# A change to a kernel

A Trainium2 kernel in raw Bass. Each change is traced through the code before it is run; then its result is given, and at the end why.

## The inputs

The reference program's inputs, by name, type and shape:

~~~text
L0_attn_x: float32 [8, 1024, 256]
L0_attn_W_in: float32 [256, 1024]
L0_attn_W_conv: float32 [512, 3]
L0_attn_W_x: float32 [512, 48]
L0_attn_W_dt: float32 [16, 512]
L0_attn_b_dt: float32 [512]
L0_attn_A_log: float32 [512, 16]
L0_attn_D_param: float32 [512]
L0_attn_W_out: float32 [512, 256]
L0_ffn_router_w: float32 [8, 256]
L0_ffn_wg: float32 [8, 256, 1024]
L0_ffn_wu: float32 [8, 256, 1024]
L0_ffn_wd: float32 [8, 1024, 256]
~~~

## The kernel

This version passes the check below. Parts that the changes do not touch are left out, as marked.

~~~python
from contextlib import ExitStack
import concourse.bass as bass
from concourse import mybir
F32 = mybir.dt.float32
F32R = mybir.dt.float32r
BF16 = mybir.dt.bfloat16
F16 = mybir.dt.float16
I32 = mybir.dt.int32
U32 = mybir.dt.uint32
U16 = mybir.dt.uint16
ACT = mybir.ActivationFunctionType
ALU = mybir.AluOpType
AX = mybir.AxisListType
P = 128
BATCH, SEQ, DM = 8, 1024, 256
TOK = BATCH * SEQ
DI, NST, RANK = 512, 16, 16
XD = RANK + 2 * NST
CL = 512
CHUNKS = TOK // CL
DT = DI // P
LT = CL // P
KD = DM // P
TILES = TOK // P
TG, TI = 4, TOK // P // 4
EPS = 1e-5
HIGH_BITS = -1 << 12
EXP_AND_LOG = "natural_log_exp_and_others"
NE, FF = 8, 1024
CAP = max(1, int(1.25 * TOK / NE))
LB = 2
N_TAPS = 3
GATE = [f"r{t}" for t in range(DT)]
FRONT = ["xd", "ud0", "ud1", "cT"] + [f"d{t}" for t in range(DT)]
RAW = [f"u{t}" for t in range(DT)]
# ... lines 36 to 45 stand in the diff
           "lg": (0, 57, 57, 61, 62)}
READ_AT = {"r0": 3, "r1": 5, "C0": 4, "C1": 11, "r2": 9, "r3": 14, "xd": 25, "cT": 27, "u0": 37, "d0": 29, "d1": 34,
           "d2": 37, "d3": 40, "u1": 45, "ud0": 48, "u2": 54, "xt0": 52, "xt1": 54, "ud1": 57, "u3": 63, "lg": 63}
BEFORE_TURN = ('C0', 'cT', 'd0', 'o1', 'r0', 'r3', 'u3', 'ud0', 'ud1')
O_BLOCKS = ((2, 3), (0, 1))
SLOTS = NST * DT
SUM_LATE_AT = 24
SEED_AT, ACC_READ_AT = (7, 9), (7, 9)
SILU_AT, EXP_AT, LN_AT, NORM_AT, GATE_AT = 19, (42, 46), (49, 50), (40, 44, 45, 47), {5: 1, 6: 0}
SMALL_AT, ADD_AT, DU_AT = 9, 15, 15
DBU = [n % 3 for n in range(NST - 1)] + [1]
DBU_BACK = [next(k for k in range(1, NST) if DBU[(n - k) % NST] == DBU[n]) for n in range(NST)]
CARRY_ORDER = [n - DBU_BACK[n] for n in range(3, NST)] + [(n - DBU_BACK[n]) % NST for n in range(3)]
CARRY_HELD = NST - 2
FIRST_DECAY_AT = 59
BG = 2
GROUPS = NST // BG
LEAD_FILLS = 12
LEAD_READS = 0
FIRST = [f"v{t}" for t in range(DT)]
FIRST_FILL_AT = {"v0": (0, 0, 0, 0, 0, 0, 2), "v1": (1, 0, 0, 0, 1, 2, 3), "v2": (0, 2, 2, 3, 3, 4, 5), "v3": (1, 5,
                 6, 6, 8, 8, 9), "r0": (0, 6, 11), "r1": (0, 11, 13), "r2": (1, 12, 14), "r3": (0, 16, 16), "xd":
# ... lines 68 to 74 stand in the diff
    def __init__(self, c, parity, main, front, raw, close):
        self.c, self.parity, self.other = c, parity, 1 - parity
        self.main, self.front, self.raw, self.close = main, front, raw, close
        self.last = close and not main
        first = isinstance(c, int) and c == 0
        fill_at = {**FILL_AT, **FIRST_FILL_AT} if first else FILL_AT
        self.fill_at = dict(sorted(fill_at.items(), key=lambda x: x[1][1]))
        self.read_at = {**READ_AT, **FIRST_READ_AT} if first else READ_AT
        self.silu_at = FIRST_SILU_AT if first else SILU_AT
        self.exp_at, self.ln_at = (FIRST_EXP_AT, FIRST_LN_AT) if first else (EXP_AT, LN_AT)
        self.soft_order = sorted(self.exp_at + self.ln_at)
        self.fills = [n for n in self.fill_at if n in GATE and main or n in FRONT and front or n in RAW and raw
                      or n in (CLOSE_LAST if self.last else CLOSE) and close or n in FIRST]
    def base(self):
        first = LEAD_FILLS + len(FIRST) + len(GATE) + len(FRONT) + len(RAW)
        if not isinstance(self.c, int) or 1 <= self.c < CHUNKS - 1:
            return self.c * len(FILL_AT) + (first - len(FILL_AT))
        if self.c < 1:
            return LEAD_FILLS
        last = first + len(FILL_AT) * (CHUNKS - 2) - len(RAW)
        return last + (len(GATE) + len(CLOSE) if self.c == CHUNKS else 0)
    def nth_full(self, name):
        return self.base() + sorted(self.fills, key=lambda x: (self.fill_at[x][-1], x not in BEFORE_TURN)).index(name)
    def base_read(self):
        k = len(VECTOR_READ)
        if not isinstance(self.c, int):
            first = LEAD_READS + len(FIRST) + len(GATE) + len(FRONT) + len(RAW)
            return self.c * (len(FILL_AT) - k) + (first - len(FILL_AT) + k)
        return self.base() - (LEAD_FILLS - LEAD_READS) - max(0, self.c - 1) * k
    def nth_read(self, name):
        read = [x for x in self.fills if x not in VECTOR_READ]
        return self.base_read() + sorted(read, key=lambda x: self.read_at[x]).index(name)
    def wait_bank(self, pe, name, ring_read, rows_summed, scanned):
        same = [x for x in self.fills if self.fill_at[x][0] == self.fill_at[name][0]]
        k = same.index(name)
        if k and same[k - 1] in VECTOR_READ:
            pe.wait_ge(rows_summed, self.c * LT - (LB if same[k - 1] == "o0" else 0))
        else:
            wait_over(pe, ring_read, self.nth_read(same[k - 1]) + 1 if k else self.base_read())
        late = [x for x in same if self.fill_at[x][1] > EARLY_SLOT]
        if self.main and self.fill_at[name][0] == EARLY_BANK and late and name == late[0]:
            pe.wait_ge(scanned, self.c * SLOTS + EARLY_SLOT + 1)
    def early_bank_free(self):
        used = [x for x in self.fills if self.fill_at[x][0] == EARLY_BANK and x in self.read_at
                and self.read_at[x] <= EARLY_AT]
        return self.nth_read(max(used, key=lambda x: self.read_at[x])) + 1 if used else self.base_read()
    def da_bank_free(self, slot):
        return self.c * SLOTS + slot - (3 if slot == EARLY_SLOT + 2 else 1)
    def state_before(self, n, back):
        if n >= back:
            return (self.c * NST + (n - back), n - back, self.parity) if self.main else None
        before_ran = self.close
        return (self.c * NST + (n - back), n - back + NST, self.other) if before_ran else None
def over_chunks(eng, emit):
    emit(Stage(0, 0, True, True, True, False))
    for c in range(1, CHUNKS - 3):
        emit(Stage(c, c % 2, True, True, True, True))
    emit(Stage(CHUNKS - 3, 1, True, True, True, True))
    emit(Stage(CHUNKS - 2, 0, True, True, False, True))
    emit(Stage(CHUNKS - 1, 1, True, False, False, True))
    emit(Stage(CHUNKS, 0, False, False, False, True))
def wait_over(eng, semaphore, value):
    if not isinstance(value, int) or value > 0:
        eng.wait_ge(semaphore, value)
def attention(nc, a, dram, k, logits, ident):
    with ExitStack() as ctx:
# ... lines 141 to 168 left out
        yacc = [sb(f"yacc{i}", [P, LB, DI]) for i in range(2)]
# ... lines 170 to 197 left out
        acc_bank = [ctx.enter_context(nc.psum_tensor(f"acc{i}", [P, DT, P], F32)) for i in range(LB)]
# ... lines 199 to 220 left out
        ring_full = sem("ring_full")
        ring_read = sem("ring_read")
# ... lines 223 to 230 left out
        da_ready = sem("da_ready")
# ... lines 232 to 246 left out
        rows_measured = sem("rows_measured")
# ... lines 248 to 250 left out
        shift_ready = sem("shift_ready")
# ... lines 252 to 270 left out
        LEAD = ["e0", "e1", "e2", "e3", "xd", "ud0", "d0", "d1", "d2", "d3", "cT", "ud1"]
        acc_flat = [acc[:].rearrange("p t q -> p (t q)") for acc in acc_bank]
        lead_bank = {"e0": acc_flat[0], "e1": acc_flat[1], "e2": hd_bank, "e3": w2_bank, "xd": gen_bank[0],
                     "ud0": gen_bank[1], "d0": da_bank[0], "d1": da_bank[1], "d2": acc_flat[0], "d3": acc_flat[1],
                     "cT": hd_bank, "ud1": w2_bank}
# ... lines 276 to 282 left out
        def _(sp):
# ... lines 284 to 305 left out
            def chunk(s):
# ... lines 307 to 315 left out
                if s.main and s.front:
                    r3_full, next_column = value(s.nth_full("r3") + 1), value(c * HALF_PADDED + (HALF_PADDED + 1 + parity))
                if s.front:
                    xd_read = value(s.nth_read("xd") + 1)
                if s.close:
                    shifted = value(c)
                for g in range(GROUPS):
# ... lines 323 to 335 left out
                    if g == 6 and s.main:
                        if s.close:
                            sp.wait_ge(shift_ready, shifted)
# ... lines 339 to 352 left out
        def _(pool):
# ... lines 354 to 361 left out
            def chunk(s):
                c, parity, other = s.c, s.parity, s.other
                for n in range(NST):
                    if n in GATE_AT and s.close and not s.last:
                        half = GATE_AT[n]
                        if half == 1:
                            pool.wait_ge(gate_ready, c)
                            pool.wait_ge(acc_read, c * LB)
# ... lines 370 to 374 left out
                    if n == SMALL_AT and s.close and not s.last:
# ... lines 376 to 382 left out
                        nc.gpsimd.tensor_tensor(shift[:], minus_mean[:], rstd[:], ALU.mult).then_inc(shift_ready, 1)
# ... lines 384 to 429 left out
            def scale_last(h):
                rows = slice(O_BLOCKS[h][0], O_BLOCKS[h][0] + LB)
                before = CHUNKS - 1
                pool.wait_ge(moments_ready, before * LT + (h + 1) * LB)
# ... lines 434 to 440 left out
                nc.gpsimd.tensor_tensor(shift[:, rows], minus_mean[:, rows], rstd[:, rows], ALU.mult
                                        ).then_inc(shift_ready, 1)
# ... lines 443 to 446 left out
        def _(act):
# ... lines 448 to 465 left out
                half = slice(h * (DT // 2), (h + 1) * (DT // 2))
                for t in range(h * (DT // 2), (h + 1) * (DT // 2)):
                    act.wait_ge(lead_relu, t + 1)
                    nc.scalar.activation(tmp[:, t, :], lead_bank[f"d{t}"][:], ACT.Abs, bias=b_dt[:, t:t + 1]
                                         ).then_inc(lead_abs, 1)
                act.wait_ge(lead_abs, (h + 1) * (DT // 2))
                nc.scalar.activation(tmp[:, half, :], tmp[:, half, :], ACT.Exp, scale=-1.0).then_inc(soft_step, 1)
                act.wait_ge(soft_step, 2 * h + 1)
                nc.scalar.activation(tmp[:, half, :], tmp[:, half, :], ACT.Ln, bias=1.0).then_inc(soft_step, 1)
            act.wait_ge(ring_full, LEAD.index("ud1") + 1)
            nc.scalar.activation(yacc[0][:, 1, :], lead_bank["ud1"][:], ACT.Copy).then_inc(lead_evicted, 1)
            act.wait_ge(a_step, 2)
            def read_fill(s, name):
                c, other = s.c, s.other
                bank = gen_bank[s.fill_at[name][0]]
                act.wait_ge(ring_full, s.nth_full(name) + 1)
                what, j = name.rstrip("0123"), int(name[-1]) if name[-1].isdigit() else 0
                if what in ("u", "v"):
                    if j == 0:
                        act.wait_ge(u_ready, c + 2 if what == "u" else 1)
                    last = nc.scalar.activation(u_raw[:, j, :], bank[:], ACT.Copy)
                elif what == "r":
                    if j == 0:
                        act.wait_ge(delta_ready, c + 1)
                    last = nc.scalar.activation(tmp[:, j, :], bank[:], ACT.Copy)
                elif what == "xd":
                    act.wait_ge(b_stored, c * 16 + 16)
                    last = nc.scalar.activation(xdT[:], bank[0:XD, :], ACT.Copy)
                elif what == "ud":
                    last = nc.scalar.activation(yacc[other][:, j, :], bank[:], ACT.Copy)
                elif what == "cT":
                    if s.close:
                        act.wait_ge(summed, c * (NST * LB))
                        act.wait_ge(scaled, c * (NST * LB))
                    last = nc.scalar.activation(c_tok[other][:], bank[:, 0:LT * XD].rearrange(
                        "p (l n) -> p l n", l=LT), ACT.Copy)
                elif what == "d":
                    if j == 0:
                        act.wait_ge(gate_ready, c + 1)
                    nc.scalar.activation(tmp[:, j, :], bank[:], ACT.Abs, bias=b_dt[:, j:j + 1])
                    last = nc.scalar.activation(delta[other][:, j, :], bank[:], ACT.Relu, bias=b_dt[:, j:j + 1])
                elif what == "C":
                    last = nc.scalar.activation(yT[:, :, j * P:(j + 1) * P], bank[:].rearrange(
                        "p (t q) -> p t q", t=DT), ACT.Copy)
                elif what == "xt":
                    last = nc.scalar.activation(x1T[:, j, :], bank[:], ACT.Copy)
                else:
                    dst = logits[:, bass.ds((c - 1) * (LT * NE), LT * NE)]
                    last = nc.scalar.activation(dst, bank[:, 0:LT * NE], ACT.Copy)
                last.then_inc(ring_read, 1)
            def scale_state(state, i):
                index, n, parity = state
                act.wait_ge(w2_ready, index * LB + (i + 1))
                if not isinstance(index, int) or index >= 2:
                    act.wait_ge(acc_added, index * LB + (i - 3))
                nc.scalar.activation(hTC[(2 * n + i) % 4][:], w2_bank[:], ACT.Copy,
                                     scale=c_tok[parity][:, LB + i, RANK + NST + n:RANK + NST + n + 1]
                                     ).then_inc(scaled, 1)
            def chunk(s):
                c, parity, other = s.c, s.parity, s.other
                for slot in range(SLOTS):
                    n, t = slot // DT, slot % DT
                    if s.main:
                        if slot == 0:
                            act.wait_ge(delta_ready, c + 1)
                        if slot != EARLY_SLOT:
# ... lines 532 to 545 stand in the diff
                        nc.scalar.activation(yT[:, :, (LB + i) * P:(LB + i + 1) * P], acc_bank[i][:], ACT.Copy
                                             ).then_inc(acc_read, 1)
                    for name in s.fills:
                        if s.read_at.get(name) == slot:
                            read_fill(s, name)
                    if s.last and slot == READ_AT["C1"]:
                        act.wait_ge(top_shifted, 1)
                        nc.scalar.activation(tops["exps"], tops["shifted"], ACT.Exp).then_inc(top_exp, 1)
                    if slot == EARLY_AT and s.main:
                        en, et = EARLY_SLOT // DT, EARLY_SLOT % DT
                        wait_over(act, ring_read, s.early_bank_free())
                        nc.scalar.activation(gen_bank[EARLY_BANK][:], delta[parity][:, et, :], ACT.Exp,
                                             scale=a_neg[:, et, en:en + 1]).then_inc(da_ready, 1)
                    if slot == s.silu_at and s.main:
                        act.wait_ge(ring_read, s.nth_read("r3") + 1)
                        if s.front:
                            act.wait_ge(du_ready, c + 1)
                            act.wait_ge(seeded, c * LB + LB)
                            nc.scalar.activation(u[:], u_raw[:], ACT.Silu).then_inc(u_ready, 1)
                        wait_over(act, gated, c * 2)
                        nc.scalar.activation(gate[:], tmp[:], ACT.Silu).then_inc(gate_ready, 1)
                        nc.scalar.preload_act_table_set(EXP_AND_LOG)
                    if slot in s.exp_at and s.front:
                        h = s.exp_at.index(slot)
                        if h == 0:
                            act.wait_ge(ring_read, s.nth_read("d3") + 1)
                        half = slice(h * (DT // 2), (h + 1) * (DT // 2))
                        nc.scalar.activation(tmp[:, half, :], tmp[:, half, :], ACT.Exp, scale=-1.0
                                             ).then_inc(soft_step, 1)
                    if slot in s.ln_at and s.front:
                        h = s.ln_at.index(slot)
                        act.wait_ge(soft_step, c * 4 + (5 + s.soft_order.index(s.exp_at[h])))
                        half = slice(h * (DT // 2), (h + 1) * (DT // 2))
                        nc.scalar.activation(tmp[:, half, :], tmp[:, half, :], ACT.Ln, bias=1.0
                                             ).then_inc(soft_step, 1)
                    if slot == FIRST_DECAY_AT and s.front and parity == 0:
                        act.wait_ge(first_scaled, c // 2 + 1)
                        nc.scalar.activation(first_da[:], first_arg[:], ACT.Exp).then_inc(first_decay, 1)
                    if slot in NORM_AT and s.close and not s.last:
                        l = NORM_AT.index(slot)
                        if l == 0:
                            act.wait_ge(shift_ready, c)
                            wait_over(act, x1_stored, c * 32 - 32)
                        nc.scalar.activation(x1[:, l, :], resid[:, l, :], ACT.Identity, bias=shift[:, l:l + 1],
                                             scale=rstd[:, l:l + 1]).then_inc(x1_ready, 1)
            def close_last(h):
                first = O_BLOCKS[h][0]
                act.wait_ge(shift_ready, CHUNKS - 1 + h + 1)
                if h == 0:
                    act.wait_ge(x1_stored, (CHUNKS - 1) * 32)
                for l in O_BLOCKS[h]:
                    nc.scalar.activation(x1[:, l, :], resid[:, l, :], ACT.Identity, bias=shift[:, l:l + 1],
                                         scale=rstd[:, l:l + 1]).then_inc(x1_ready, 1)
                act.wait_ge(closing_turned, h + 1)
                nc.scalar.activation(x1T[:, :, first * P:(first + LB) * P], da_bank[h][:].rearrange(
                    "p (k q) -> p k q", k=KD), ACT.Copy).then_inc(closing_copied, 1)
            over_chunks(act, chunk)
            for h in range(len(O_BLOCKS)):
                close_last(h)
            act.wait_ge(closing_routed, 1)
            nc.scalar.activation(logits[:, (CHUNKS - 1) * LT * NE:CHUNKS * LT * NE], w2_bank[:, 0:LT * NE], ACT.Copy
                                 ).then_inc(ring_read, 1)
        @block.vector
        def _(dve):
            dve.wait_ge(consts_set, N_CONSTS)
# ... lines 611 to 617 left out
            nc.vector.tensor_tensor(k["earlier"][:], k["same_rows"][:], behind[:], ALU.mult).then_inc(table_step, 1)
# ... lines 619 to 639 left out
            dve.wait_ge(ring_full, LEAD.index("xd") + 1)
            nc.vector.tensor_copy(xdT[:], lead_bank["xd"][0:XD, :]).then_inc(lead_copied, 1)
# ... lines 642 to 645 left out
            dve.wait_ge(ring_full, LEAD.index("cT") + 1)
            nc.vector.tensor_copy(c_tok[0][:], lead_bank["cT"][:, 0:LT * XD].rearrange("p (l n) -> p l n", l=LT)
# ... lines 648 to 665 left out
            def add_state(s, state, l):
                index, n, parity = state
                dve.wait_ge(hd_ready, index * LB + (l + 1))
                if n == 0 and index == 0:
                    dve.wait_ge(lead_evicted, DT + 2)
                    dve.wait_ge(lead_copied, 2)
                elif n == 0:
                    dve.wait_ge(ring_read, s.base_read())
                else:
                    dve.wait_ge(summed, index * LB + (l - 1))
                nc.vector.scalar_tensor_tensor(
                    out=yacc[parity][:, l, :], in0=hd_bank[:],
                    scalar=c_tok[parity][:, l, RANK + NST + n:RANK + NST + n + 1],
                    in1=yacc[parity][:, l, :], op0=ALU.mult, op1=ALU.add).then_inc(summed, 1)
# ... lines 680 to 682 left out
                dve.wait_ge(ring_full, s.nth_full(name) + 1)
                wait_over(dve, x1_ready, c * LT - LT)
                for l in O_BLOCKS[int(name[1])]:
                    nc.vector.tensor_tensor(resid[:, l, :], gen_bank[s.fill_at[name][0]][:, l % 2 * DM:(l % 2 + 1) * DM],
                                            x_rows[:, l, :], ALU.add).then_inc(rows_summed, 1)
            def measure_rows(s, name):
                dve.wait_ge(rows_summed, s.c * LT - (LB if name == "o0" else 0))
                for l in O_BLOCKS[int(name[1])]:
                    nc.vector.bn_stats(stats[:, l, :], resid[:, l, :]).then_inc(rows_measured, 1)
            def aggregate_rows(s, name):
                for l in O_BLOCKS[int(name[1])]:
                    nc.vector.bn_aggr(mean_var[:, l, :], stats[:, l, :]).then_inc(moments_ready, 1)
            chain = [0]
            def link(*several):
                for ins in several:
                    chain[0] += 1
                    ins.then_inc(top_step, 1)
                dve.wait_ge(top_step, chain[0])
            def close_last(s):
                v, c = nc.vector, s.c
                scores = logits[:, 0:EARLY * NE].rearrange("p (t e) -> p t e", e=NE)
                dve.wait_ge(ring_read, Stage(CHUNKS - 1, 1, True, False, False, True).nth_read("lg") + 1)
                link(v.tensor_reduce(tops["row_max"], scores, AX.X, ALU.max))
                v.tensor_tensor(tops["shifted"], scores, tops["row_max"].to_broadcast([P, EARLY, NE]), ALU.subtract
                                ).then_inc(top_shifted, 1)
                dve.wait_ge(gate_ready, c)
                dve.wait_ge(acc_read, c * LB)
                late = slice(LB * P, LT * P)
                v.tensor_tensor(yT[:, :, late], yT[:, :, late], gate[:, :, late], ALU.mult).then_inc(gated, 1)
                dve.wait_ge(ring_read, s.nth_read("C1") + 1)
                early = slice(0, LB * P)
                v.tensor_tensor(yT[:, :, early], yT[:, :, early], gate[:, :, early], ALU.mult).then_inc(gated, 1)
                first_choice(v, link, tops, EARLY, k["first_wins"][:], scores)
                sum_rows(s, "o0")
                measure_rows(s, "o0")
                dve.wait_ge(rows_measured, c * LT - LB)
                dve.wait_ge(shift_ready, c - 1)
                aggregate_rows(s, "o0")
                dve.wait_ge(top_exp, 1)
                left_over(v, link, tops)
                sum_rows(s, "o1")
                measure_rows(s, "o1")
                dve.wait_ge(rows_measured, c * LT)
                aggregate_rows(s, "o1")
                second_choice(v, link, tops, EARLY, k["first_wins"][:])
                link(v.tensor_tensor(k["fw"][:, :, :, 0:TI - 1].rearrange("p g e i -> p i g e"),
                                     by_group(tops["equal"]), by_group(tops["key"]), ALU.add))
            def chunk(s):
                c, parity = s.c, s.parity
                for slot in range(SLOTS):
                    n, t = slot // DT, slot % DT
                    if s.main:
                        dve.wait_ge(da_ready, c * 64 + DA_ORDER.index(slot) + 1)
                        if t == 0:
                            if parity == 0:
                                dve.wait_ge(dbu_ready, c * NST + n + 1)
                            else:
                                dve.wait_ge(folded, (c - 1) // 2 * NST + n + 1)
                            done = n - DBU_BACK[n]
                            if done >= 0 or s.close:
                                dve.wait_ge(w2_ready, c * (NST * LB) + LB * done + LB)
                            if done >= 0 and parity == 0:
                                dve.wait_ge(carried, c * (NST // 2) + CARRY_ORDER.index(done) + 1)
                            if done < 0 and parity == 1:
                                dve.wait_ge(carried, c * (NST // 2) + (CARRY_ORDER.index(done + NST) + 1 - NST // 2))
# ... lines 748 to 755 stand in the diff
                        if s.close and not s.last:
                            sum_rows(s, "o0")
                            measure_rows(s, "o0")
                        if s.main:
                            add_state(s, s.state_before(n, 1), 1)
                        if s.close and not s.last:
                            dve.wait_ge(rows_measured, c * LT - LB)
                            wait_over(dve, shift_ready, c - 1)
                            aggregate_rows(s, "o0")
                    if slot == SUM_LATE_AT and s.close and not s.last:
                        sum_rows(s, "o1")
                        measure_rows(s, "o1")
                    if slot == SUM_LATE_AT + 1 and s.close and not s.last:
                        dve.wait_ge(rows_measured, c * LT)
                        aggregate_rows(s, "o1")
            over_chunks(dve, chunk)
            close_last(Stage(CHUNKS, 0, False, False, False, True))
        @block.tensor
        def _(pe):
            pe.wait_ge(xt_loaded, 16)
            pe.wait_ge(w_loaded, 16)
            for t in range(DT):
                for k in range(KD):
                    last = nc.tensor.matmul(lead_bank[f"e{t}"][:], w_staging[:, k, t * P:(t + 1) * P],
                                            xT[:, k, N_TAPS - 1:N_TAPS - 1 + CL], start=k == 0, stop=k == KD - 1)
                last.then_inc(ring_full, 1)
            pe.wait_ge(weights_in, N_WEIGHTS * 16)
            for t in range(DT):
                if t < DT - 1:
                    pe.wait_ge(lead_u, t + 1)
                else:
                    pe.wait_ge(u_ready, 1)
                last = nc.tensor.matmul(lead_bank["xd"][0:XD, :], w_x[:, t, :], u[:, t, :], start=t == 0, stop=t == DT - 1)
            last.then_inc(ring_full, 1)
            pe.wait_ge(diag_ready, DT)
            def lead_ud(j):
                for t in range(DT):
                    last = nc.tensor.matmul(lead_bank[f"ud{j}"][:, t * P:(t + 1) * P], u[:, t, j * P:(j + 1) * P],
                                            diag_d[:, t, :], start=True, stop=True)
                last.then_inc(ring_full, 1)
            lead_ud(0)
            pe.wait_ge(lead_copied, 1)
            for t in range(DT):
                nc.tensor.matmul(lead_bank[f"d{t}"][:], w_dt[:, t * P:(t + 1) * P], xdT[0:RANK, :], start=True, stop=True
                                 ).then_inc(ring_full, 1)
            for l in range(LT):
                last = nc.tensor.matmul(lead_bank["cT"][:, l * XD:(l + 1) * XD], xdT[:, l * P:(l + 1) * P],
                                        ident[0:XD, 0:XD], start=True, stop=True)
            last.then_inc(ring_full, 1)
            lead_ud(1)
            pe.wait_ge(late_in, N_LATE * 16)
            pe.wait_ge(taps_ready, N_TAPS)
            def fill(s, name, part):
                c, other = s.c, s.other
                bank = gen_bank[s.fill_at[name][0]]
                parts = len(s.fill_at[name]) - 1
                if part == 0:
                    s.wait_bank(pe, name, ring_read, rows_summed, scanned)
                what, j = name.rstrip("0123"), int(name[-1]) if name[-1].isdigit() else 0
                if what in ("u", "v"):
                    if j == 0 and part == 0:
                        pe.wait_ge(xt_loaded, c * 16 + 48 if what == "u" else 32)
                    if name == "v1" and part == 0:
                        pe.wait_ge(lead_evicted, DT + 1)
                    tap, k = part // KD, part % KD
                    last = nc.tensor.matmul(bank[:], w_u[:, tap, k, j * P:(j + 1) * P], xT[:, k, tap:tap + CL],
                                            start=part == 0, stop=part == parts - 1)
                elif what == "r":
                    if j == 0 and part == 0:
                        pe.wait_ge(xr_loaded, c * 16 + 16)
                    last = nc.tensor.matmul(bank[:], w_r[:, part, j * P:(j + 1) * P], xT_r[:, part, :], start=part == 0,
                                            stop=part == KD - 1)
                elif what == "xd":
                    if part == 0:
                        pe.wait_ge(u_ready, c + 2)
                    last = nc.tensor.matmul(bank[0:XD, :], w_x[:, part, :], u[:, part, :], start=part == 0,
                                            stop=part == DT - 1)
                elif what == "cT":
                    pe.wait_ge(ring_read, s.nth_read("xd") + 1)
# ... lines 835 to 841 left out
                        last = nc.tensor.matmul(bank[:, t * P:(t + 1) * P], u[:, t, j * P:(j + 1) * P],
                                                diag_d[:, t, :], start=True, stop=True)
                elif what == "C":
                    pe.wait_ge(summed, c * (NST * LB) + (j - 1))
                    for t in range(DT):
                        last = nc.tensor.transpose(bank[:, t * P:(t + 1) * P], yacc[other][:, j, t * P:(t + 1) * P],
                                                   ident[:])
                elif what == "o":
                    if part == 0:
                        pe.wait_ge(gated, c * 2 + (j - 1))
                    for l, t in [(l, t) for l in O_BLOCKS[j] for t in range(DT)][2 * part:2 * part + 2]:
                        last = nc.tensor.matmul(bank[:, l % 2 * DM:(l % 2 + 1) * DM], yT[:, t, l * P:(l + 1) * P],
                                                w_out[:, t, :], start=t == 0, stop=t == DT - 1)
                elif what == "xt":
                    if j == 0:
                        pe.wait_ge(x1_ready, c * LT)
                    for l in range(LT):
                        last = nc.tensor.transpose(bank[:, l * P:(l + 1) * P], x1[:, l, j * P:(j + 1) * P], ident[:])
                else:
                    if part == 0:
                        pe.wait_ge(ring_read, s.nth_read("xt1") + 1)
                    for k in range(KD):
                        last = nc.tensor.matmul(bank[:, part * NE:(part + 1) * NE], x1T[:, k, part * P:(part + 1) * P],
                                                w_rt[:, k, :], start=k == 0, stop=k == KD - 1)
                if part == parts - 1:
                    last.then_inc(ring_full, 1)
            def turn(state, l):
                index, n, _ = state
                if l < LB:
                    wait_over(pe, summed, index * LB + l)
                    bank, done = hd_bank, hd_ready
                else:
                    wait_over(pe, scaled, index * LB + (l - LB))
                    bank, done = w2_bank, w2_ready
                for t in range(DT):
                    last = nc.tensor.transpose(bank[:, t * P:(t + 1) * P], hst[DBU[n]][:, t, l * P:(l + 1) * P],
                                               ident[:])
                last.then_inc(done, 1)
            def accumulate(state, i):
                index, n, _ = state
                pe.wait_ge(scaled, index * LB + (i + 1))
                for t in range(DT):
                    last = nc.tensor.matmul(acc_bank[i][:, t, :], hTC[(2 * n + i) % 4][:, t * P:(t + 1) * P], ident[:],
                                            start=False, stop=n == NST - 1, is_transpose=True, skip_group_check=True)
                last.then_inc(acc_added, 1)
            def seed(s, i):
                c = s.c
                pe.wait_ge(u_ready, c + 1)
                if s.close:
                    pe.wait_ge(acc_read, c * LB + (i - 1))
                for t in range(DT):
                    last = nc.tensor.matmul(acc_bank[i][:, t, :], diag_d[:, t, :], u[:, t, (LB + i) * P:(LB + i + 1) * P],
                                            start=t == 0, stop=False, skip_group_check=True)
                last.then_inc(seeded, 1)
            def chunk(s):
                c = s.c
                for slot in range(SLOTS):
                    n, q = slot // DT, slot % DT
                    one, two = s.state_before(n, 1), s.state_before(n, 2)
                    for name in s.fills:
                        if name in BEFORE_TURN:
                            for part in [k for k, at in enumerate(s.fill_at[name][1:]) if at == slot]:
                                fill(s, name, part)
                    if slot == DT and c == 0:
                        pe.wait_ge(lead_evicted, DT + 2)
                        pe.wait_ge(lead_copied, 2)
# ... lines 908 to 914 stand in the diff
                        seed(s, SEED_AT.index(slot))
                    for name in s.fills:
                        if name not in BEFORE_TURN:
                            for part in [k for k, at in enumerate(s.fill_at[name][1:]) if at == slot]:
                                fill(s, name, part)
            def close_last(h):
                first = O_BLOCKS[h][0]
                pe.wait_ge(x1_ready, (CHUNKS - 1) * LT + (h + 1) * LB)
                for kk in range(KD):
                    for i in range(LB):
                        last = nc.tensor.transpose(da_bank[h][:, (kk * LB + i) * P:(kk * LB + i + 1) * P],
                                                   x1[:, first + i, kk * P:(kk + 1) * P], ident[:])
                last.then_inc(closing_turned, 1)
                pe.wait_ge(closing_copied, h + 1)
                for l in O_BLOCKS[h]:
                    for kk in range(KD):
                        last = nc.tensor.matmul(w2_bank[:, l * NE:(l + 1) * NE], x1T[:, kk, l * P:(l + 1) * P],
                                                w_rt[:, kk, :], start=kk == 0, stop=kk == KD - 1)
                if h == len(O_BLOCKS) - 1:
                    last.then_inc(closing_routed, 1)
            over_chunks(pe, chunk)
            for h in range(len(O_BLOCKS)):
                close_last(h)
def make_ident(nc, ident):
    with nc.semaphore("ident_step") as ident_step, nc.Block() as block:
        @block.gpsimd
        def _(pool):
            nc.gpsimd.memset(ident[:], 0.0).then_inc(ident_step, 1)
            pool.wait_ge(ident_step, 1)
            nc.gpsimd.affine_select(out=ident[:], in_=ident[:], compare_op=ALU.not_equal, fill=1.0, base=0,
                                    pattern=[[-1, P]], channel_multiplier=1).then_inc(ident_step, 1)
            pool.wait_ge(ident_step, 2)
ST = CAP // P
SJ = 2
JT = ST // SJ
CHUNK = ((0, 4), (4, 3), (7, 3))
UNITS = (2, 4, 5)
JC = len(CHUNK)
FT_ = FF // P
NS = JC * FT_
WIDE = 4 * P
LAG, HS = 3, 6
PIECE = 2 * KD * P
PIECES = FT_ + FT_ // 2
NV = 5
QT = TILES // 8
PREPARE_AT = {1: (0, 1), 2: (2, 3), 3: (4, 5), 5: (6, 7), 6: (8, 9), 7: (10, 11), 9: (12, 13)}
LIST_AT = {6: (0, 1), 7: (2, 3), 8: (4, 5), 10: (6, 7)}
READ_LIST_AT = 11
TURN_AT = {16: 0, 17: 1, 18: 2}
LATE_TURN_AT = {1: 3, 2: 4}
FIRST_TURN_AT = {1: 2, 2: 3, 3: 4}
EVICT_AT = {LAG + FT_ * (j + 1): j for j in range(JC - 1)}
EVICT_LAST_AT = LAG - 1
G = 4
NG = TILES // G
ROW_BUFFERS = 14
IN_LIST, FREE_ROWS = 5, 2
ON_ACT = [3] * NG
FIRST_NORM_AT, NORM_LAG = 5, 4
MEASURE_OWN_AT = {15: 0, 22: 1}
OWN_NORM_AT = 21
LAST = NE - 1
def weight_buffers(nc, ctx):
    def sb(name, shape, dt=F32):
        return ctx.enter_context(nc.sbuf_tensor(name, shape, dt))
# ... lines 981 to 1039 left out
def route(nc, a, k, w, logits, ident):
    with ExitStack() as ctx:
# ... lines 1042 to 1047 left out
        tops.update({name: sb(f"last_{name}", [P, LT, 1])[:] for name in TOP_THIN})
        same_expert, same_rows = k["same_expert"], k["same_rows"]
        minus_half_same, earlier = k["minus_half_same"], k["earlier"]
# ... lines 1051 to 1070 left out
        slot = sb("slot", [P, 4 * P], U16)
        bank = ctx.enter_context(nc.psum_tensor("flip", [P, 4 * P], F32))
        total = ctx.enter_context(nc.psum_tensor("total", [P, 3], F32))
        before = [ctx.enter_context(nc.psum_tensor(f"before{i}", [P, 1], F32)) for i in range(2)]
# ... lines 1075 to 1178 left out
        def _(dve):
# ... lines 1180 to 1263 left out
            link(v.tensor_scalar(slot[:], bank[:], float(P - 1), None, ALU.add))
            def flat(t):
                return t[:].rearrange("p g e i -> p (g e i)")
            mark(v.tensor_scalar(flat(k["low"]), slot[:], P - 1, None, ALU.bitwise_and))
            link(v.tensor_scalar(flat(k["high"]), slot[:], 7, None, ALU.logical_shift_right))
def experts(nc, a, k, w, dram, ident, out):
    with ExitStack() as ctx:
# ... lines 1271 to 1360 left out
        shift_ready = sem("shift_ready2")
# ... lines 1362 to 1412 left out
        def _(pool):
# ... lines 1414 to 1443 left out
            def root(k):
# ... lines 1445 to 1453 left out
                nc.gpsimd.tensor_tensor(pair_shift[k][:], pair_minus_mean[k][:], pair_rstd[k][:], ALU.mult
                                        ).then_inc(shift_ready, 1)
                normalise(2 * k)
                normalise(2 * k + 1)
            def normalise(i):
                pool.wait_ge(shift_ready, i // 2 + 1)
# ... lines 1460 to 1708 left out
        def _(act):
# ... lines 1710 to 1738 left out
            def normalise(i):
                act.wait_ge(shift_ready, i // 2 + 1)
# ... lines 1741 to 1792 left out
        def _(pe):
# ... lines 1794 to 1807 left out
            def turn(e, u):
                pe.wait_ge(gathered[u], (e + 1) * (SJ * 16))
                if u == 0:
                    pe.wait_ge(token_ready, e + 1)
                if u >= 2:
                    pe.wait_ge(tr_read, e * JT + u - 1)
                for kk in range(KD):
                    for s in range(SJ):
                        last = nc.tensor.transpose(tr_bank[u % 2][:, kk, s * P:(s + 1) * P],
                                                   xg[:, u * SJ + s, kk * P:(kk + 1) * P], ident[:])
                last.then_inc(tr_full, 1)
# ... lines 1819 to 1851 left out
            def expert(e, par, kind):
                if kind == "start":
                    make_list(0, range(8), True)
                    for u in range(UNITS[0]):
                        turn(0, u)
                    return
                late = FIRST_TURN_AT if kind == "mid0" else LATE_TURN_AT
                for n in range(NS):
# ... lines 1860 to 1862 left out
                    if n in late:
                        turn(e, late[n])
# ... lines 1865 to 1870 left out
                    if n in TURN_AT:
                        turn(e + 1, TURN_AT[n])
# ... lines 1873 to 1876 left out
def build(nc, a, out):
    with ExitStack() as ctx:
# ... lines 1879 to 1890 left out
        k.update({
# ... lines 1892 to 1925 left out
~~~

## The check

Each version is built for the chip and then run in the instruction-level simulator with its race detector on. The run must end, and the outputs must be finite and agree with the reference within bounds. A version can fail by a data race, a semaphore race, a deadlock, NaN or inf, wrong values, a read of memory that it has not written, or a refusal by the build. The simulator fills memory that was never written with NaN and refuses most reads of bytes that still belong to an earlier tile.

## Change 1, to the kernel above

~~~diff
--- before.py
+++ after.py
@@ -36,10 +36,15 @@
 CLOSE = ["C0", "C1", "o0", "o1", "xt0", "xt1", "lg"]
 CLOSE_LAST = CLOSE[:4]
 VECTOR_READ = ("o0", "o1")
-EARLY_SLOT, EARLY_AT, EARLY_BANK, EARLY_STATE = 20, 16, 1, 4
+EARLY_SLOT, EARLY_AT, EARLY_BANK, EARLY_STATE = 20, 15, 1, 4
+SUM_AT = {4 * n + 2 * l + 1: (n, l) for n in range(16) for l in range(2) if n != EARLY_STATE + 1}
+SUM_AT.update({17: SUM_AT.pop(15), 18: SUM_AT[17]})
+TURN_ORDER = {n: ((0,), (2,), (1,), (3,)) for n in range(16)}
+TURN_ORDER[EARLY_STATE] = ((2,), (), (0,), (3, 1))
+TURN_ORDER[EARLY_STATE + 1] = ((0,), (1,), (2,), (3,))
 DA_ORDER = sorted(range(64), key=lambda slot: EARLY_AT + 0.5 if slot == EARLY_SLOT else slot)
 FILL_AT = {"r0": (0, 0, 1), "r1": (1, 1, 4), "C0": (0, 3), "r2": (0, 6, 7), "C1": (1, 8), "r3": (1, 11, 11),
-           "o0": (0, 14, 16, 17, 18), "o1": (1, 21, 21, 22, 23), "xd": (0, 21, 23, 23, 23), "cT": (0, 26),
+           "o0": (0, 15, 16, 17, 18), "o1": (1, 21, 22, 23, 23), "xd": (0, 21, 23, 23, 23), "cT": (0, 26),
            "u0": (1, 27, 29, 30, 31, 33, 34), "d0": (0, 28), "d1": (0, 30), "d2": (0, 35),
            "u1": (1, 37, 39, 40, 40, 41, 43), "d3": (0, 37), "u2": (1, 45, 45, 46, 50, 50, 50), "ud0": (0, 46),
            "xt0": (0, 49), "xt1": (0, 52), "u3": (1, 54, 56, 57, 59, 60, 61), "ud1": (0, 55),
@@ -68,7 +73,7 @@
                  (0, 20, 21, 22, 24), "u0": (1, 21, 22, 24, 27, 27, 28), "cT": (0, 28), "d0": (1, 32), "d1": (0,
                  32), "d2": (1, 33), "u1": (1, 38, 38, 40, 41, 42, 46), "d3": (0, 35), "ud0": (0, 46), "u2": (1, 46,
                  49, 50, 52, 52, 54), "ud1": (0, 51), "u3": (0, 55, 56, 59, 60, 61, 62)}
-FIRST_READ_AT = {"r0": 12, "r1": 15, "r2": 16, "r3": 18, "xd": 27, "cT": 30, "u0": 31, "d0": 33, "d1": 35, "d2": 37,
+FIRST_READ_AT = {"r0": 12, "r1": 14, "r2": 15, "r3": 18, "xd": 27, "cT": 30, "u0": 31, "d0": 33, "d1": 35, "d2": 37,
                  "u1": 48, "d3": 39, "ud0": 51, "u2": 62, "ud1": 54, "u3": 63, "v0": 3, "v1": 4, "v2": 6, "v3": 13}
 FIRST_SILU_AT, FIRST_EXP_AT, FIRST_LN_AT = 20, (42, 44), (47, 48)
 class Stage:
@@ -532,14 +537,14 @@
                             wait_over(act, scanned, s.da_bank_free(slot))
                             nc.scalar.activation(da_bank[t % 2][:], delta[parity][:, t, :], ACT.Exp,
                                                  scale=a_neg[:, t, n:n + 1]).then_inc(da_ready, 1)
-                    if t == 3 and s.state_before(n, 1) is not None:
+                    if t == (0 if n == EARLY_STATE else 1) and s.state_before(n, 2) is not None:
+                        scale_state(s.state_before(n, 2), 1)
+                    if t == (2 if n == EARLY_STATE else 3) and s.state_before(n, 1) is not None:
                         if n == 1 and c == 0:
                             act.wait_ge(lead_copied, 2)
                         elif n == 1:
                             act.wait_ge(ring_read, s.base_read())
                         scale_state(s.state_before(n, 1), 0)
-                    if t == 1 and s.state_before(n, 2) is not None:
-                        scale_state(s.state_before(n, 2), 1)
                     if slot in ACC_READ_AT and s.close:
                         i = ACC_READ_AT.index(slot)
                         act.wait_ge(acc_added, c * (NST * LB) + (i - 1))
@@ -748,8 +753,8 @@
                         decay = gen_bank[EARLY_BANK] if slot == EARLY_SLOT else da_bank[t % 2]
                         nc.vector.tensor_tensor_scan(hst[DBU[n]][:, t, :], decay[:], dbu[DBU[n]][:, t, :],
                                                      0.0, ALU.mult, ALU.add).then_inc(scanned, 1)
-                    if t % 2 == 1 and n != EARLY_STATE + 1 and s.state_before(n, 1) is not None:
-                        add_state(s, s.state_before(n, 1), t // 2)
+                    if slot in SUM_AT and s.state_before(SUM_AT[slot][0], 1) is not None:
+                        add_state(s, s.state_before(SUM_AT[slot][0], 1), SUM_AT[slot][1])
                     if slot == EARLY_SLOT:
                         if s.main:
                             add_state(s, s.state_before(n, 1), 0)
@@ -908,7 +913,8 @@
                     if q == 0 and one is not None:
                         pe.wait_ge(scanned, one[0] * DT + DT)
                     if one is not None:
-                        turn(one, ((0, 1, 2, 3) if n == EARLY_STATE + 1 else (0, 2, 1, 3))[q])
+                        for l in TURN_ORDER[n][q]:
+                            turn(one, l)
                     if q % 2 == 1 and two is not None:
                         accumulate(two, q // 2)
                     if slot in SEED_AT and s.main:
~~~

### Trace

1. The diff, in order.
   - `EARLY_AT` 16 → 15: moves the early decay, which is written into `gen_bank[1]` for slot 20, and its place in `DA_ORDER`.
   - `SUM_AT`: which slot of the vector queue adds which half of a state (`hd_bank`, `yacc`, `summed`).
   - `TURN_ORDER`: which `l` blocks tensor turns in each slot (`hd_bank`, `w2_bank`, `hd_ready`, `w2_ready`).
   - `FILL_AT`: `o0` starts at 15 (bank 0), and `o1` becomes 21, 22, 23, 23 (bank 1).
   - `FIRST_READ_AT`: `r1` 15 → 14, `r2` 16 → 15.
   - Scalar chunk: `scale_state` comes at t 0 and 2 when n is 4, and at t 1 and 3 elsewhere.
   - Vector chunk: the adds follow `SUM_AT`.
   - Tensor chunk: the turns follow `TURN_ORDER`.

2. The tables by hand. The comprehension gives keys 4n+2l+1, without 21 and 23. In the `update`, `SUM_AT.pop(15)` yields (3,1) and `SUM_AT[17]` is still (4,0) when read. The result is 13:(3,0), 17:(3,1), 18:(4,0), 19:(4,1), 25:(6,0). The pair (5,0),(5,1) stays in the `slot == EARLY_SLOT` block. Each half of each state is therefore added once, in state order.
   `TURN_ORDER[4]` covers 2, 0, 3, 1, each once. `TURN_ORDER[5]` is 0, 1, 2, 3 as before, and the other rows are 0, 2, 1, 3 as before. Both names are module globals defined after `EARLY_STATE`.

3. `hd_bank` has one buffer; are its writer and reader still paired? Let X be the index of state 3 (n=3), turned in slots 16 to 19. State 2 has index X-1.
   - Slot 14: tensor turns l=1 of state 2. Vector adds it in slot 17, making `summed` 2X.
   - Slot 18: `turn` l=0 waits `summed` >= 2X, met by slot 17. Vector's slot 18 add waits `hd_ready` >= 2X+1.
   - Slot 19: l=3, then l=1, which waits `summed` >= 2X+1, met by slot 18. Vector's slot 19 add waits `hd_ready` >= 2X+2.
   - Slot 20: l=0 of state 4 waits `summed` >= 2X+2, met by slot 19.

   Every overwrite waits for the preceding read. The `yacc` wait `index * LB + (l - 1)` asks for the same row's previous add, which stands earlier in vector's queue.

4. `w2_bank` and `scaled`. Slot 15: scalar scales state 2, i=0; tensor's l=3 waits `scaled` 2X-1. Slot 16: scalar scales state 2, i=1 after `w2_ready` 2X. Tensor's l=2 of state 3 waits `scaled` 2X. Slot 18: scalar scales state 3, i=0 after `w2_ready` 2X+1. Slot 19: l=3 waits `scaled` 2X+1. Slot 21: scalar scales state 3, i=1, and tensor's l=2 in slot 22 waits `scaled` 2X+2. The increments keep their order, so each wait counts the intended one.

5. The `hTC` ring. State 3, i=0 writes `hTC[2]`, last read by accumulate of state 1, i=0 in slot 13. The wait `acc_added` >= 2X-3 is exactly that accumulate. Accumulates of state 2 in slots 17 and 19 need `scaled` 2X-1 and 2X, given in slots 15 and 16. Those of state 3 in slots 21 and 23 need 2X+1 and 2X+2, given in slots 18 and 21.

6. Does reuse of `hst` suffer because state 3 now ends with l=1 after l=3? The scan at n=6 writes `hst[0]`, which held state 3, and waits only on `w2_ready` and `carried`. `w2_ready` rises at l=3, before the l=1 turn has read its columns, so that wait alone would leave l=1 open. Vector, however, passed `dve.wait_ge(hd_ready, index * LB + (l + 1))` with 2X+2 in slot 19, before slot 24. That increment is on the last transpose of l=1, so the read is complete. The elided gpsimd and sync lines could also use `w2_ready`; nothing printed shows another writer of `hst`.

7. The early decay at 15. `DA_ORDER` becomes 0..15, 20, 16, and so on. Scalar emits slot 15's decay, then its fill reads, then the early decay, then slot 16's: the same sequence. Vector waits 17 for slot 20 and 18 for slot 16 (plus 64c). `da_bank_free(22)` gives slot 18's scan, 19 increments, the last user of `da_bank[0]`.

8. Is `gen_bank[1]` free then? In middle chunks bank 1 holds r1, C1, r3, then o1 from 21. r3 is filled in 11 and read in 14, so `early_bank_free` returns its read. In chunk 0 bank 1 holds v1, v3, r2, then u0 from 21. r2 fills in 12 and 14. With `"r2": 15` the test `<= EARLY_AT` includes it, and its read is emitted before the early decay within slot 15. At 16 it would have been missed, so the two edits agree. In the last main chunk (15), with r1, r3 and C1 present, the result is the same. The next filler, o1 or u0, waits `scanned` >= 64c+21, which is slot 20's scan.

9. Read numbering in chunk 0: r0 12, v3 13, r1 14, r2 15, r3 18 is the former order, so `nth_read` matches emission. r1's fill ends in tensor slot 13 and r2's in 14, both before scalar's read slots. r3 in bank 0 waits for r1's read in 14.

10. The fills. `o0` has four parts, 15 to 18, in bank 0, after r2's read in 9. `o1` has four parts. It ends at 23 along with xd, and `BEFORE_TURN` contains o1, so both `nth_full` and issue order put o1 first. `sum_rows` reads o0 in slot 20 and o1 in slot 24, after fills ending 18 and 23. Each l group finishes its four matmuls before the next group's `start` clears the bank's bits. That `start` clears bits and not data, as the Trainium skill's PSUM page says.

11. A cycle? Tensor slot 15 does its turn first, then o0 waits `gated` 2c-1, from gpsimd's n=5. That gate's printed waits are `gate_ready` c and `acc_read` 2c, the latter reached by scalar slot 9. Vector runs to slot 17 without tensor past 14, so the scans that gpsimd could want proceed. Scalar slot 16 needs the turn of tensor slot 15, which precedes o0. Scalar 18 needs tensor 16, vector 18 needs tensor 18, which needs vector 17, and tensor 19 needs scalar 18 and vector 18. Scalar's silu in slot 19 waits `gated` 2c, but slots 16 to 19 of vector and tensor need nothing after it. All edges point backwards.

12. Edges. In chunk 0, `state_before(0,1)` is None, and the n==1 waits move with their branch. In stage 16 `main` is false: slots 1 and 3 still add state 15, slots 17 to 19 get None, and scaling of states 14 and 15 follows the ordinary t 1 and 3.

13. Forecast. No fault was found. The riskiest new access is the l=1 turn of state 3 reading `hst[0]` after `w2_ready` is already complete; the slot 19 wait on `hd_ready` 2X+2 in `add_state` closes it. Remaining doubt sits in the elided gpsimd and sync lines. The version should pass.

Verdict before the run: it passes the check (chance of passing: 90 in 100).

### Result

The version passed the check. It also gave the right result on a Trainium2 chip.

## Why change 1 passed

A near version failed with a data race:

~~~text
PsumBankConflict: PSUM bank conflict (core 0): Activation WRITE(gen1) and the earlier PE WRITE(gen1) both use PSUM bank 7, partitions 0-31, and nothing orders them: the earlier instruction is PE instruction #122 and engine Activation is only synchronized with PE instructions through #117.
Prior Instruction I-11605 :  PE Matmult out=[dt.float32@gen1_set:[[512, 128], [1, 512]]] in=[dt.float32@xT_r_set+512:[[1024, 128], [1, 512]], dt.float32@w_r_set+768:[[1024, 128], [1, 128]]] start_tensor_calc=False stop_tensor_calc=True tile_size=(128, 128) tile_position=(0, 0)  update:S[ring_full]++1
[cut]
~~~

From that version to this one:

~~~diff
--- before.py
+++ after.py
@@ -45,5 +45,5 @@
 DA_ORDER = sorted(range(64), key=lambda slot: EARLY_AT + 0.5 if slot == EARLY_SLOT else slot)
 FILL_AT = {"r0": (0, 0, 1), "r1": (1, 1, 4), "C0": (0, 3), "r2": (0, 6, 7), "C1": (1, 8), "r3": (1, 11, 11),
-           "o0": (0, 15, 16, 17, 18), "o1": (1, 21, 21, 22, 23), "xd": (0, 21, 23, 23, 23), "cT": (0, 26),
+           "o0": (0, 15, 16, 17, 18), "o1": (1, 21, 22, 23, 23), "xd": (0, 21, 23, 23, 23), "cT": (0, 26),
            "u0": (1, 27, 29, 30, 31, 33, 34), "d0": (0, 28), "d1": (0, 30), "d2": (0, 35),
            "u1": (1, 37, 39, 40, 40, 41, 43), "d3": (0, 37), "u2": (1, 45, 45, 46, 50, 50, 50), "ud0": (0, 46),
@@ -74,5 +74,5 @@
                  32), "d2": (1, 33), "u1": (1, 38, 38, 40, 41, 42, 46), "d3": (0, 35), "ud0": (0, 46), "u2": (1, 46,
                  49, 50, 52, 52, 54), "ud1": (0, 51), "u3": (0, 55, 56, 59, 60, 61, 62)}
-FIRST_READ_AT = {"r0": 12, "r1": 15, "r2": 16, "r3": 18, "xd": 27, "cT": 30, "u0": 31, "d0": 33, "d1": 35, "d2": 37,
+FIRST_READ_AT = {"r0": 12, "r1": 14, "r2": 15, "r3": 18, "xd": 27, "cT": 30, "u0": 31, "d0": 33, "d1": 35, "d2": 37,
                  "u1": 48, "d3": 39, "ud0": 51, "u2": 62, "ud1": 54, "u3": 63, "v0": 3, "v1": 4, "v2": 6, "v3": 13}
 FIRST_SILU_AT, FIRST_EXP_AT, FIRST_LN_AT = 20, (42, 44), (47, 48)
@@ -762,9 +762,9 @@
                             sum_rows(s, "o0")
                             measure_rows(s, "o0")
-                            dve.wait_ge(rows_measured, c * LT - LB)
-                            wait_over(dve, shift_ready, c - 1)
                         if s.main:
                             add_state(s, s.state_before(n, 1), 1)
                         if s.close and not s.last:
+                            dve.wait_ge(rows_measured, c * LT - LB)
+                            wait_over(dve, shift_ready, c - 1)
                             aggregate_rows(s, "o0")
                     if slot == SUM_LATE_AT and s.close and not s.last:
~~~

The most fragile place is chunk 0's early decay. Scalar writes it into `gen_bank[1]` in slot 15, one slot sooner than before, and there the bank still carries r2. The guard at the write itself is `wait_over(act, ring_read, s.early_bank_free())`, which counts only fills of that bank with `self.read_at[x] <= EARLY_AT`.

With `"r2": 15` the chosen fill is r2. Chunk 0's reads run v0, v1, v2, r0, v3, r1, r2, so the wait is `ring_read` >= 7. Scalar's read of r2 itself follows `ring_full`, so r2's matmuls are complete.

The near version kept `"r1": 15, "r2": 16` beside `EARLY_AT` 15. The filter dropped r2, chose v3, and asked for `ring_read` >= 5, which r2's fill may follow. The message shows this pair: Activation WRITE(gen1) against PE #122, synchronized only through #117. Offsets `w_r_set+768` (512 + 2·128) and `xT_r_set+512` identify r2, part 1.

The old kernel used 16 for both `EARLY_AT` and r2, so `<=` included it. The deciding rule is in the code's order: r2's read, with its `ring_full` wait, has to stand before the early decay in scalar's queue. The message and the Trainium skill's PSUM page supply the reason: two engines on one bank and quadrant must be ordered.

The near version's other differences, the `o1` slots and the moved vector waits, do not touch this pair.

The trace in hindsight. The forecast was right. Step 8 decided it: "At 16 it would have been missed" is exactly the near version's fault. Step 13 nevertheless ranked the `hst[0]` turn as riskier.

Step 6, "waits only on `w2_ready` and `carried`": the scan also waits `da_ready` and `dbu_ready` or `folded`, and for done >= 0 `carried` is waited on only at parity 0.

Step 11, "Vector runs to slot 17 without tensor past 14": slot 17's decay follows scalar slot 16's `scale_state`, which waits `w2_ready` 2X from tensor slot 15. No cycle follows, since that turn precedes o0.

Steps 6 and 11 rested on left-out gpsimd and sync lines. The pass settles their doubt for the simulator, and the chip run gave the right result.

To carry over. When a hand-scheduled write into a shared PSUM bank moves to an earlier slot, recompute which fill its guard selects in every stage table, the first chunk's included. A slot comparison such as `<= EARLY_AT` can silently drop the last occupant.
